# A change to a kernel

A Trainium2 kernel in raw Bass for eight cores. Each change is traced through the code before it is run; then its result is given, and at the end why.

## The inputs

The reference program's inputs, by name, type and shape, before any split over the cores:

~~~text
L0_attn_x: float32 [4, 1024, 128]
L0_attn_Wq: float32 [128, 128]
L0_attn_Wk: float32 [128, 128]
L0_attn_Wv: float32 [128, 128]
L0_attn_Wo: float32 [128, 128]
L0_attn_bo: float32 [128]
L0_attn_rel_emb: float32 [17]
L0_ffn_W_in: float32 [128, 128]
L0_ffn_b_in: float32 [128]
L0_ffn_W_gate: float32 [128, 8]
L0_ffn_b_gate: float32 [8]
L0_ffn_W1: float32 [8, 128, 512]
L0_ffn_b1: float32 [8, 512]
L0_ffn_W2: float32 [8, 512, 128]
L0_ffn_b2: float32 [8, 128]
L0_ffn_W_out: float32 [128, 128]
L0_ffn_b_out: float32 [128]
~~~

## The kernel

This version passes the check below. Parts that the changes do not touch are left out, as marked.

~~~python
from contextlib import ExitStack
import concourse.bass as bass
from concourse import mybir
F32 = mybir.dt.float32
BF16 = mybir.dt.bfloat16
I32 = mybir.dt.int32
ALU = mybir.AluOpType
ACT = mybir.ActivationFunctionType
AXX = mybir.AxisListType.X
P = 128
CORES = 8
BATCH = 4
SEQ = 1024
TILES = SEQ // P
QS = TILES // 2
CHUNK = 512
TPC = CHUNK // P
EXPERTS = 8
HID = 512
HT = HID // P
# ... lines 21 to 36 left out
def columns(*widths):
    at, out = 0, {}
    for name, n in widths:
        out[name] = slice(at, at + n)
# ... lines 41 to 44 left out
P1, P1_ALL = columns(("w_in", P), ("w_gate", EXPERTS), ("b_in", 1), ("b_gate", EXPERTS), ("b1", EXPERTS * HT),
# ... lines 46 to 66 left out
def build(nc, x, k1, p1, p2, w1, w2, out):
    ctx = ExitStack()
    with ctx:
        def sb(name, shape, dt=F32):
            return ctx.enter_context(nc.sbuf_tensor(name, shape, dt))
        def sem(name):
            return ctx.enter_context(nc.semaphore(name))
        PS = ctx.enter_context(nc.psum_tensor("PS", [P, 8, CHUNK], F32))
        bank = [PS[:, i, :] for i in range(8)]
        X = sb("X", [P, TILES, P])
# ... lines 77 to 86 left out
        w2_hi, w2_lo = (weights[:, k, :].rearrange("p (e t d) -> p e t d", e=EXPERTS, t=HT) for k in (2, 3))
        stage_km = sb("stage_km", [P, 2 * W_PART])
        stage = stage_km[:].rearrange("p (w n) -> p w n", w=2)
        w2_turned = stage[:, 1, :].rearrange("p (e t h) -> p e t h", e=EXPERTS, t=HT)
# ... lines 91 to 98 left out
        shared = sb("shared", [P, (EXPERTS + HT) * CHUNK])
        shared_at = [0]
        def part_of_shared(*shape):
# ... lines 102 to 104 left out
            first = shared_at[0]
            shared_at[0] += n
            return shared[:, first:first + n].rearrange(f"p ({' '.join(names)}) -> p {' '.join(names)}",
                                                        **dict(zip(names, shape)))
        mid32 = part_of_shared(HT, CHUNK)
        mid_hi, mid_lo = sb("mid_hi", [P, 2, HT, CHUNK], BF16), sb("mid_lo", [P, 2, HT, CHUNK], BF16)
# ... lines 111 to 124 left out
        Kfull = [sb("Kfull", [P, GROUPS, CHUNK], BF16), mid_hi[:, 0, :, :]]
        RING = 4
        shared_at[0] = 0
        T = part_of_shared(RING, 4, BAND)
        cs, turned = part_of_shared(2, CHUNK), part_of_shared(CHUNK)
        mxp = sb("mxp", [P, RING, 4, 3])
        M4 = sb("M4", [P, RING, P], BF16)
        nmax, nmr = sb("nmax", [P, RING, 4]), sb("nmr", [P, RING, 4])
        PT = sb("PT", [P, RING, 4, P])
        rec = sb("rec", [P, 4 * QS])
        ctxn = xnT[:, 1, :]
        s_x = [sem(f"x_loaded{c}") for c in range(2)]
        s_k1, s_p1, s_p2 = sem("constants_loaded"), sem("first_parameters_loaded"), sem("parameters_loaded")
        s_st1 = [sem(f"w1_staged{k}") for k in range(PIECES)]
        s_st2 = [sem(f"w2_staged{k}") for k in range(PIECES)]
        s_hi, s_lo = sem("w1_hi_ready"), sem("w1_lo_ready")
        s_fold, s_hi2, s_lo2 = sem("w2_folded"), sem("w2_hi_ready"), sem("w2_lo_ready")
        s_vc = sem("vector_chain")
        s_bf = sem("bf16_constants_ready")
        s_b2full, s_b2sum, s_b2hi, s_b2 = (sem("b2_" + n) for n in ("folded", "summed", "hi_ready", "ready"))
# ... lines 145 to 150 stand in the diff
                "lg_ready", "rt_d", "rt_e", "route_ready", "rT_full", "rT_ready", "b2_full", "b2_added",
                "up_full", "mid32_ready", "hi_act", "hi_dve", "lo_dve", "lo_pool", "dn_full", "added")}
        F = {1: ffn_semaphores(1), 2: ffn_semaphores(2)}
        a = {s_: sem("attn_" + s_) for s_ in (
            "xn_ready", "tr_full", "hi_ready", "lo_ready", "x_biased", "pr_full", "pr_hi", "pr_done", "k_ready",
            "k_first", "k_second", "v_full", "v_ready", "nmax_ready", "m_chain", "m4_ready", "nm_ready", "mt_full", "mt_done", "td_ready", "s_full",
            "exp_done", "pv_done", "cs_ready", "ctxn_ready",
            "o_full", "x_added")}
        b_full = [sem(f"attn_b_full{u}") for u in range(2)]
        b_free = [sem(f"attn_b_free{u}") for u in range(2)]
        block = ctx.enter_context(nc.Block())
        chain = [0]
        def gap(dve, ins):
            chain[0] += 1
            count = chain[0]
            ins.then_inc(s_vc, 1)
            yield
            dve.wait_ge(s_vc, count)
        def advance(steps, n):
            for _ in range(n):
                next(steps, None)
# ... lines 172 to 175 left out
        def wait_bank(pe, b):
            if reader[b] is not None:
                pe.wait_ge(*reader[b])
        def dve_layer_norm(dve, t0, tiles, xn_ready):
            ts = slice(t0, t0 + tiles)
            for t in range(t0, t0 + tiles):
                ins = dve.bn_stats(bn[:, t, :], X[:, t, :])
            yield from gap(dve, ins)
            for t in range(t0, t0 + tiles):
                ins = dve.bn_aggr(mv[:, t, :], bn[:, t, :])
            yield from gap(dve, ins)
            yield from gap(dve, dve.tensor_scalar(var_eps[:, ts], mv[:, ts, 1], LN_EPS, None, ALU.add))
            yield from gap(dve, dve.tensor_scalar(rstd[:].bitcast(I32)[:, ts], var_eps[:].bitcast(I32)[:, ts], -0.5, ROOT_GUESS,
                                        ALU.mult, ALU.add))
            for _ in range(NEWTON_STEPS):
                yield from gap(dve, dve.scalar_tensor_tensor(out=newton[:, ts], in0=rstd[:, ts], scalar=-0.5, in1=rstd[:, ts],
                                                   op0=ALU.mult, op1=ALU.mult))
                yield from gap(dve, dve.tensor_tensor(newton[:, ts], newton[:, ts], var_eps[:, ts], ALU.mult))
                yield from gap(dve, dve.scalar_tensor_tensor(out=rstd[:, ts], in0=newton[:, ts], scalar=1.5, in1=rstd[:, ts],
                                                   op0=ALU.add, op1=ALU.mult))
            for t in range(t0, t0 + tiles):
                dve.tensor_scalar(xn[:, t, :], X[:, t, :], mv[:, t, 0:1], rstd[:, t:t + 1],
                                  ALU.subtract, ALU.mult).then_inc(xn_ready, 1)
                yield
        def pe_transpose_tiles(pe, b, t0, tiles, xn_ready, seen, tr_full):
            wait_bank(pe, b)
            for k in range(tiles):
                pe.wait_ge(xn_ready, seen + k + 1)
                ins = pe.matmul(bank[b][:, P * k:P * (k + 1)], xn[:, t0 + k, :], ident, start=(k == 0), stop=True,
                                is_transpose=True, skip_group_check=True)
            ins.then_inc(tr_full, 1)
        PIECE = EPP * HID
        NEXT_PIECE = (0, 1, 4)
        def piece(k):
            return slice(k * PIECE, (k + 1) * PIECE)
# ... lines 211 to 213 left out
        def pool_w1_lo(pool, k):
            pool.wait_ge(s_hi, k + 1)
            for half in range(2):
                cols = slice(k * PIECE + half * PIECE // 2, k * PIECE + (half + 1) * PIECE // 2)
                ins = pool.tensor_tensor(weights[:, 1, cols], stage[:, 0, cols], weights[:, 0, cols], ALU.subtract)
# ... lines 219 to 221 left out
        def pe_fold(pe, e):
# ... lines 223 to 226 left out
            for ht in range(HT):
                ins = pe.matmul(bank[b][:, P * ht:P * (ht + 1)], w2_turned[:, e, ht, :], w_out, start=(ht == 0),
                                stop=True, skip_group_check=True)
            ins.then_inc(s_fold, 1)
            reader[b] = (s_lo2, e + 1)
        def act_fold(act, e):
            act.wait_ge(s_fold, e + 1)
            act.activation(w2_hi[:, e, :, :].rearrange("p t d -> p (t d)"), bank[fold_bank(e)], ACT.Identity,
                           scale=0.5).then_inc(s_hi2, 1)
        def dve_fold(dve, e):
            dve.wait_ge(s_hi2, e + 1)
            dve.scalar_tensor_tensor(out=w2_lo[:, e, :, :].rearrange("p t d -> p (t d)"), in0=bank[fold_bank(e)],
                                     scalar=0.5, in1=w2_hi[:, e, :, :].rearrange("p t d -> p (t d)"),
# ... lines 240 to 247 left out
            act.activation(b2_hi[:], b2o[:], ACT.Identity, scale=0.5).then_inc(s_b2hi, 1)
        def dve_fold_bias(dve):
            dve.wait_ge(s_b2full, 1)
            dve.tensor_tensor(b2o[:], bank[B2_BANK][0:PAIR, 0:P], b_out[0:PAIR, :], ALU.add).then_inc(s_b2sum, 1)
        def dve_fold_bias_lo(dve):
            dve.wait_ge(s_b2hi, 1)
            dve.scalar_tensor_tensor(out=b2_lo[:], in0=b2o[:], scalar=0.5, in1=b2_hi[:],
                                     op0=ALU.mult, op1=ALU.subtract).then_inc(s_b2, 1)
        CHUNKS = {1: ((0, TPC), (TPC, TPC)), 2: ((0, QS // 2), (QS // 2, QS // 2))}
        def tiles_of(n, c):
            t0, tiles = CHUNKS[n][c]
            return slice(t0, t0 + tiles)
        def tokens_of(n, c):
            t0, tiles = CHUNKS[n][c]
            return slice(P * t0, P * (t0 + tiles))
        def width_of(n, c):
# ... lines 264 to 271 stand in the diff
        def units_of(n, c, q, first, last):
            start = width_of(n, c) * (q % UNIT_BUFFERS[n])
            return mid32[:, first:last, start:start + width_of(n, c)]
        def wait_part(engine, n, kind, q, k):
            column = {"hi": 2, "lo": 3}[kind]
            who = PARTS[n][k][column]
            mine = [i for i, part in enumerate(PARTS[n]) if part[column] == who]
            engine.wait_ge(F[n][f"{kind}_{who}"], q * len(mine) + mine.index(k) + 1)
        def pe_ffn_transposes(pe, n, c):
            t0, tiles = CHUNKS[n][c]
            b = INPUT_BANKS[n, c][0]
            pe_transpose_tiles(pe, b, t0, tiles, F[n]["xn_ready"], normed(n, c) - tiles, F[n]["tr_full"])
            reader[b] = (F[n]["xnT_ready"], c + 1)
        def pe_ffn_hidden(pe, n, c):
            pe.wait_ge(F[n]["xnT_ready"], c + 1)
            b = INPUT_BANKS[n, c][1]
            wait_bank(pe, b)
            pe.matmul(bank[b][:, 0:width_of(n, c)], w_in, xnT[:, c, 0:width_of(n, c)], start=True,
                      stop=True).then_inc(F[n]["h_full"], 1)
            reader[b] = (F[n]["h32_ready"], c + 1)
        def pe_ffn_gate(pe, n, c):
            b = INPUT_BANKS[n, c][2]
            pe.wait_ge(F[n]["h32_ready"], c + 1)
            wait_bank(pe, b)
            for k in range(CHUNKS[n][c][1]):
                ins = pe.matmul(bank[b][:, EXPERTS * k:EXPERTS * (k + 1)], h32[:, c, P * k:P * (k + 1)],
                                w_gate, start=(k == 0), stop=True, skip_group_check=True)
            ins.then_inc(F[n]["lg_full"], 1)
            reader[b] = (F[n]["lg_ready"], c + 1)
        def ffn_pe(pe, n):
            f, CH = F[n], len(CHUNKS[n])
            def route_rows(c):
                t0, tiles = CHUNKS[n][c]
# ... lines 305 to 308 left out
                for k in range(tiles):
                    ins = pe.matmul(bank[7][0:PAIR, P * k:P * (k + 1)], route_pair[:, t0 + k, :], ident_bf[:],
                                    start=(k == 0), stop=True, skip_group_check=True)
                ins.then_inc(f["rT_full"], 1)
                reader[7] = (f["rT_ready"], c + 1)
            def bias_sum(c):
# ... lines 315 to 318 left out
                for k in range(CHUNKS[n][c][1]):
                    o, r = bank[6][:, P * k:P * (k + 1)], routeT[:, P * k:P * (k + 1)]
                    pe.matmul(o, r, b2_hi[:], start=(k == 0), stop=False, skip_group_check=True)
                    ins = pe.matmul(o, r, b2_lo[:], start=False, stop=True, skip_group_check=True)
                ins.then_inc(f["b2_full"], 1)
                reader[6] = (f["b2_added"], c + 1)
            def up(c, e):
                cols, width = tokens_of(n, c), width_of(n, c)
                if n == 1 and c == 0 and e % EPP == 0:
                    pe.wait_ge(s_lo, e // EPP + 1)
                if e == 0:
                    pe.wait_ge(f["hi_ready"], c + 1)
                    pe.wait_ge(f["lo_ready"], c + 1)
                for ht in range(HT):
                    i = (c * EXPERTS + e) * HT + ht
                    if i >= HT:
                        pe.wait_ge(f["hi_act" if n == 1 else "mid32_ready"], i + 1 - HT)
                    w_h, w_l = w1_hi[:, e, P * ht:P * (ht + 1)], w1_lo[:, e, P * ht:P * (ht + 1)]
                    pe.matmul(bank[ht][:, 0:width], w_h, t_hi[:, cols], start=True, stop=False)
                    pe.matmul(bank[ht][:, 0:width], w_h, t_lo[:, cols], start=False, stop=False)
# ... lines 339 to 359 stand in the diff
                pe.wait_ge(s_k1, 16)
                pe.wait_ge(s_p1, 16)
                pe_ffn_transposes(pe, n, 0)
                pe_ffn_hidden(pe, n, 0)
                pe_fold(pe, 0)
                pe_ffn_gate(pe, n, 0)
                pe_fold(pe, 1)
                pe_fold_bias(pe)
            for c in range(CH):
                for e in range(EXPERTS):
                    up(c, e)
                    if e == ROUTE_AT[n, c]:
                        route_rows(c)
                    if c and n == 1:
                        if e >= 5:
                            attn_pe_project(pe, 2 * (e - 5))
                    if e:
                        down(c, e - 1)
                    elif c:
                        down(0, EXPERTS - 1)
                    if n == 1 and c == 0 and e < EXPERTS - 2:
                        pe_fold(pe, e + 2)
                    if (n, c, e) == (1, 1, 3):
                        attn_pe_input(pe, 0)
                    if (n, c, e) == (2, 0, 1):
# ... lines 385 to 392 stand in the diff
            if n == 1:
                for i in BEHIND:
                    attn_pe_project(pe, i)
        def act_ffn_transposed(act, n, c):
            act.wait_ge(F[n]["tr_full"], c + 1)
            act.activation(xnT[:, c, 0:width_of(n, c)], bank[INPUT_BANKS[n, c][0]][:, 0:width_of(n, c)],
                           ACT.Identity).then_inc(F[n]["xnT_ready"], 1)
        def act_ffn_hidden_hi(act, n, c):
            act.wait_ge(F[n]["h32_ready"], c + 1)
            act.activation(t_hi[:, tokens_of(n, c)], h32[:, c, 0:width_of(n, c)],
                           ACT.Identity).then_inc(F[n]["hi_ready"], 1)
        def act_route_exp(act, n, c):
            ts = tiles_of(n, c)
            act.wait_ge(F[n]["rt_d"], c + 1)
            act.activation(rt2[:, ts], rt1[:, ts], ACT.Exp).then_inc(F[n]["rt_e"], 1)
        def ffn_act(act, n):
            f, CH = F[n], len(CHUNKS[n])
# ... lines 410 to 414 left out
                act.wait_ge(s_k1, 16)
                act.activation(ident_bf[:], ident, ACT.Identity)
                act.activation(neg_bf[:], neg, ACT.Identity).then_inc(s_bf, 1)
                act.wait_ge(s_p1, 16)
                act_ffn_transposed(act, n, 0)
                act_w1_hi(act, 0)
                act_ffn_hidden_hi(act, n, 0)
                act_fold(act, 0)
            for c in range(CH):
                for e in range(EXPERTS):
                    s, q = e % 2, c * EXPERTS + e
                    if n == 1 and c == 0 and e in NEXT_PIECE:
                        act_w1_hi(act, NEXT_PIECE.index(e) + 1)
                    if n == 1 and c == 0 and e < EXPERTS - 1:
                        act_fold(act, e + 1)
                    if e == ROUTE_AT[n, c] + 1:
# ... lines 431 to 437 stand in the diff
                            act_attention_weights(act, e)
                    if q >= 2:
                        act.wait_ge(f["dn_full"], q - 1)
                    width = width_of(n, c)
                    for k, (first, last, hi_by, _) in enumerate(PARTS[n]):
                        if q >= UNIT_BUFFERS[n]:
                            wait_part(act, n, "lo", q - UNIT_BUFFERS[n], k)
                        for ht in range(first, last):
                            act.wait_ge(f["up_full"], q * HT + ht + 1)
                            act.activation(units_of(n, c, q, ht, ht + 1)[:, 0, :], bank[ht][:, 0:width], ACT.Relu,
                                           bias=b1[:, HT * e + ht:HT * e + ht + 1]).then_inc(f["mid32_ready"], 1)
                            if n == 1:
                                act.activation(mid_hi[:, s, ht, 0:width], bank[ht][:, 0:width], ACT.Relu,
                                               bias=b1[:, HT * e + ht:HT * e + ht + 1]).then_inc(f["hi_act"], 1)
                        if n == 2 and hi_by == "act":
                            act.wait_ge(f["mid32_ready"], q * HT + last)
                            act.activation(mid_hi[:, s, first:last, 0:width], units_of(n, c, q, first, last),
# ... lines 455 to 465 stand in the diff
                            attn_act_input(act, 0)
                        if e >= 5:
                            attn_act_project(act, 2 * (e - 5))
                            attn_act_project(act, 2 * (e - 5) + 1)
            if n == 1:
                for i in BEHIND:
                    attn_act_project(act, i)
        def dve_ffn_hidden(dve, n, c):
            dve.wait_ge(F[n]["h_full"], c + 1)
            dve.tensor_scalar(h32[:, c, 0:width_of(n, c)], bank[INPUT_BANKS[n, c][1]][:, 0:width_of(n, c)], b_in, None,
                              ALU.add).then_inc(F[n]["h32_ready"], 1)
        def dve_ffn_hidden_lo(dve, n, c):
            cols = tokens_of(n, c)
            dve.wait_ge(F[n]["hi_ready"], c + 1)
            dve.tensor_tensor(t_lo[:, cols], h32[:, c, 0:width_of(n, c)], t_hi[:, cols],
                              ALU.subtract).then_inc(F[n]["lo_ready"], 1)
        def dve_ffn_gate(dve, n, c):
            tiles = CHUNKS[n][c][1]
            dve.wait_ge(F[n]["lg_full"], c + 1)
            dve.tensor_tensor(logits[:, tiles_of(n, c), :],
                              bank[INPUT_BANKS[n, c][2]][:, 0:tiles * EXPERTS].rearrange("p (t e) -> p t e", t=tiles),
                              b_gate.unsqueeze(1).to_broadcast([P, tiles, EXPERTS]),
                              ALU.add).then_inc(F[n]["lg_ready"], 1)
            dve.wait_ge(F[n]["lg_ready"], c + 1)
# ... lines 490 to 495 left out
        STEPS_TO_EXP = 12
        def route_weights(dve, n, c):
            ts = tiles_of(n, c)
            bc = [P, CHUNKS[n][c][1], EXPERTS]
            ordb = order.unsqueeze(1).to_broadcast(bc)
            lg, o1, o2, rm, rte = (v[:, ts, :] for v in (logits, oh1, oh2, rtmp, route))
            t1, t2, r1, r2 = (v[:, ts] for v in (top1, top2, rt1, rt2))
            yield from largest(dve, bc, ordb, lg, o1, t1, r1)
            yield from gap(dve, dve.scalar_tensor_tensor(out=rm, in0=o1, scalar=LOWEST, in1=lg,
                                                         op0=ALU.mult, op1=ALU.add))
            yield from largest(dve, bc, ordb, rm, o2, t2, r1)
            dve.tensor_tensor(r1, t2, t1, ALU.subtract).then_inc(F[n]["rt_d"], 1)
            yield
            dve.wait_ge(F[n]["rt_e"], c + 1)
            yield from gap(dve, dve.tensor_scalar(t1, r2, 1.0, None, ALU.add))
# ... lines 511 to 513 left out
            yield from gap(dve, dve.tensor_tensor(o2, o2, r2.unsqueeze(2).to_broadcast(bc), ALU.mult))
            yield from gap(dve, dve.tensor_tensor(rte, o1, o2, ALU.add))
            if n == 1 and c == 0:
                dve.wait_ge(s_zero, 1)
            yield from gap(dve, dve.tensor_copy(route_pair[:, ts, 0:EXPERTS], rte))
            dve.tensor_tensor(route_pair[:, ts, LOW_ROWS:PAIR], rte, route_pair[:, ts, 0:EXPERTS],
                              ALU.subtract).then_inc(F[n]["route_ready"], 1)
        def ffn_dve(dve, n):
            f, CH = F[n], len(CHUNKS[n])
            def parts(c, e, between, n_between):
                s, q = e % 2, c * EXPERTS + e
                if q >= 2:
                    dve.wait_ge(f["dn_full"], q - 1)
                width = width_of(n, c)
                for k, (first, last, hi_by, lo_by) in enumerate(PARTS[n]):
                    hi, lo = mid_hi[:, s, first:last, 0:width], mid_lo[:, s, first:last, 0:width]
                    units = units_of(n, c, q, first, last)
# ... lines 531 to 550 stand in the diff
                Xc = X[:, t0:t0 + tiles, :]
                dve.wait_ge(f["b2_full"], c + 1)
                dve.wait_ge(f["added"], c * EXPERTS + e)
                dve.tensor_tensor(Xc, bank[6][:, 0:P * tiles].rearrange("p (t d) -> p t d", t=tiles), Xc,
                                  ALU.add).then_inc(f["b2_added"], 1)
                dve.wait_ge(f["b2_added"], c + 1)
            if n == 1:
                dve.wait_ge(s_x[0], 16)
                finish(dve_layer_norm(dve, *CHUNKS[n][0], f["xn_ready"]))
                dve_ffn_hidden(dve, n, 0)
                dve_ffn_hidden_lo(dve, n, 0)
                dve_ffn_gate(dve, n, 0)
                dve_fold(dve, 0)
            points = sum(part[2:4].count("dve") for part in PARTS[n])
            small = route_weights(dve, n, 0) if n == 1 else iter(())
# ... lines 566 to 572 stand in the diff
                            dve_fold_bias(dve)
                            advance(small, STEPS_TO_EXP - 3)
                        if (c, e) == (0, 2):
                            dve.wait_ge(s_x[1], 16)
                            small = dve_layer_norm(dve, *CHUNKS[n][1], f["xn_ready"])
                        if (c, e) == (0, 6):
                            dve_ffn_hidden(dve, 1, 1)
                        if (c, e) == (0, 4):
                            small = table
                        if (c, e) == (0, 7):
                            dve_ffn_hidden_lo(dve, 1, 1)
                            dve_ffn_gate(dve, 1, 1)
                            small = route_weights(dve, 1, 1)
                        if (c, e) == (1, 1):
                            dve.wait_ge(f["added"], EXPERTS)
                            small = dve_layer_norm(dve, 0, TPC, a["xn_ready"])
                        if (c, e) == (1, 4):
                            small = table
                        if small is table:
                            pace = 1
                        elif (c, e) in ((1, 1), (1, 2)):
                            pace = 2
                    else:
# ... lines 596 to 608 stand in the diff
                        dve_fold(dve, e + 1)
# ... lines 610 to 623 stand in the diff
                        if e >= 5:
                            attn_dve_project(dve, 2 * (e - 5))
# ... lines 626 to 632 stand in the diff
                        add(0, EXPERTS - 1)
                    if (n, c) == (1, 1) and e >= 5:
                        attn_dve_project(dve, 2 * (e - 5) + 1)
            add(CH - 1, EXPERTS - 1)
            if n == 1:
                for i in BEHIND:
                    attn_dve_project(dve, i)
        def ffn_pool(pool, n):
            f, CH = F[n], len(CHUNKS[n])
            if n == 1:
                for k in range(PIECES):
                    pool_w1_lo(pool, k)
                for step in range(4):
                    pool_attention_weights(pool, step)
                for part in range(2):
                    attn_pool_keys(pool, KEYS[0], 2 * part, 2 * part + 2)
                return
            for c in range(CH):
                for e in range(EXPERTS):
                    s, q = e % 2, c * EXPERTS + e
                    first, last, width = *PARTS[n][0][0:2], width_of(n, c)
                    wait_part(pool, n, "hi", q, 0)
                    if q >= 2:
                        pool.wait_ge(f["dn_full"], q - 1)
                    pool.tensor_tensor(mid_lo[:, s, first:last, 0:width], units_of(n, c, q, first, last),
                                       mid_hi[:, s, first:last, 0:width], ALU.subtract).then_inc(f["lo_pool"], 1)
        def dve_band(dve):
# ... lines 660 to 663 left out
            for dist in range(CLIP):
                yield from gap(dve, dve.scalar_tensor_tensor(out=A[:, EDGE:], in0=shift[:, 144 + dist:144 + dist + P + CLIP],
                                                             scalar=rel_diff[:, dist:dist + 1], in1=A[:, EDGE:],
                                                             op0=ALU.mult, op1=ALU.add))
            yield from gap(dve, dve.tensor_scalar(A[:], A[:], rel[:, CLIP:CLIP + 1], None, ALU.add))
            dve.tensor_scalar(msk[:], neg, 0.0, None, ALU.is_lt)
            yield from gap(dve, dve.tensor_scalar(m2[:], A[:, P:], -1.0, 1.0, ALU.mult, ALU.add))
            yield from gap(dve, dve.tensor_tensor(m2[:], m2[:], msk[:], ALU.mult))
            yield from gap(dve, dve.tensor_tensor(A[:, P:], A[:, P:], m2[:], ALU.add))
            dve.tensor_copy(A0[:, P:], A[:, P:])
            yield from gap(dve, dve.tensor_scalar(keep[:], c1[:, K1["pad"]], -1.0, 1.0, ALU.mult, ALU.add))
            yield from gap(dve, dve.tensor_scalar(A0[:, 0:P], A[:, 0:P], keep[:], c1[:, K1["pad"]],
                                                  ALU.mult, ALU.add))
# ... lines 677 to 680 left out
        def act_attention_weights(act, step):
# ... lines 682 to 687 left out
            elif step == 1:
# ... lines 689 to 709 left out
        KEYS = [i for i, (what, _) in enumerate(PROJ) if what in (KEY_EVEN, KEY_ODD)]
# ... lines 711 to 722 left out
        def attn_dve_input(dve, chunk):
            cols = slice(CHUNK * chunk, CHUNK * (chunk + 1))
            dve.wait_ge(a["hi_ready"], chunk + 1)
            dve.tensor_tensor(t_lo[:, cols], bank[ATTN_INPUT_BANK[chunk]], t_hi[:, cols],
                              ALU.subtract).then_inc(a["lo_ready"], 1)
        def attn_pe_project(pe, i):
            what, g = PROJ[i]
            chunk = 1 if what == KEY_EVEN else 0
            cols = slice(CHUNK * chunk, CHUNK * (chunk + 1))
# ... lines 732 to 737 left out
            pe.matmul(bank[b], wa_hi[:, w, g, :], t_hi[:, cols], start=True, stop=False)
            pe.matmul(bank[b], wa_lo[:, w, g, :], t_hi[:, cols], start=False, stop=False)
            if i in (0, EVEN):
                pe.wait_ge(a["lo_ready"], chunk + 1)
            pe.matmul(bank[b], wa_hi[:, w, g, :], t_lo[:, cols], start=False, stop=True).then_inc(a["pr_full"], 1)
# ... lines 743 to 752 left out
        def attn_dve_project(dve, i):
# ... lines 754 to 756 left out
            if what in (FAR, NEAR):
                dst = QF[:, g, :] if what == FAR else QB[:, g, :]
                dve.scalar_tensor_tensor(out=dst, in0=hi, scalar=c1[:, K1["qlo"]], in1=src,
                                         op0=ALU.mult, op1=ALU.add).then_inc(a["pr_done"], 1)
                return
            lo = 0
            if what == KEY_EVEN:
                lo = P
                dve.scalar_tensor_tensor(out=keys_full(i)[:, 0:P], in0=hi[:, 0:P], scalar=c1[:, K1["klo0"]],
                                         in1=src[:, 0:P], op0=ALU.mult, op1=ALU.add)
            dve.scalar_tensor_tensor(out=keys_full(i)[:, lo:], in0=hi[:, lo:], scalar=c1[:, K1["klo"]],
                                     in1=src[:, lo:], op0=ALU.mult, op1=ALU.add).then_inc(a["pr_done"], 1)
# ... lines 769 to 771 left out
        def attn_pool_keys(pool, i, first=0, last=4):
# ... lines 773 to 776 left out
            for j in range(first, last):
# ... lines 778 to 780 left out
            if last == 4:
# ... lines 782 to 800 left out
        def attn_pe_values(pe, r):
            wait_bank(pe, value_bank(r))
            for k in range(TPC):
                tok = slice(P * (TPC * r + k), P * (TPC * r + k + 1))
                o = bank[value_bank(r)][:, P * k:P * (k + 1)]
                pe.matmul(o, t_hi[:, tok], wv_hi[:], start=(k == 0), stop=False, skip_group_check=True)
                pe.matmul(o, t_hi[:, tok], wv_lo[:], start=False, stop=False, skip_group_check=True)
                ins = pe.matmul(o, t_lo[:, tok], wv_hi[:], start=False, stop=True, skip_group_check=True)
# ... lines 809 to 828 left out
        HALVES = [(t, n, u) for t, (g, s) in enumerate(STAGES) for n in range(len(far_steps(s))) for u in range(2)]
        UNITS = [(t, kt) for t, (g, s) in enumerate(STAGES) for kt in range(2 * s + 2)]
        def lowered_by(t):
            return sum(s > 0 for _, s in STAGES[:t + 1])
        last_unit = [max(i for i, (t, _) in enumerate(UNITS) if t == st) for st in range(len(STAGES))]
# ... lines 834 to 838 left out
        def attention_events():
# ... lines 840 to 847 left out
            def values_before(last):
                nonlocal values_done
                while values_done < last:
                    values(values_done)
                    values_done += 1
            def values(i):
                ev.append(("PV", i))
                t = UNITS[i][0]
                if i == last_unit[t] and t % QS == QS - 1:
                    w = t // QS
                    ev.append(("CS", w))
                    if w != LAST_BLOCK:
                        small.extend((k + 2 * m + 1, step, w) for m, step in enumerate(("N", "O")))
# ... lines 861 to 870 left out
            while k <= len(HALVES) or ready or lowered is not None or lower is not None or small or late or norm or route:
# ... lines 872 to 876 left out
                if lowered is not None:
                    ready.extend(i for i, (st, _) in enumerate(UNITS) if st == lowered)
# ... lines 879 to 905 left out
                if norm:
                    norm -= 1
                    ev.append(("LN", norm))
                    if not norm:
                        small.extend((k + 2 * m + 1, step, 0) for m, step in enumerate(("FT", "FH", "FG")))
# ... lines 911 to 921 left out
        def pe_event(pe, kind, i):
            if kind == "B":
# ... lines 924 to 936 left out
                qs = slice(P * s, P * (s + 1))
                for j in (2 * u, 2 * u + 1):
                    if band:
                        pe.matmul(bank[j][:, far + P:far + BAND], ident_bf[:], neg_bf[:],
                                  start=True, stop=False, skip_group_check=True)
                    if far:
                        ins = pe.matmul(bank[j][:, 0:far], QF[:, g, qs], KM[:, g, j, k0:k1_],
                                        start=not band, stop=True, skip_group_check=True)
                    if band:
                        ins = pe.matmul(bank[j][:, far:far + BAND], QB[:, g, qs], KM[:, g, j, k1_:k1_ + BAND],
                                        start=False, stop=True, skip_group_check=True)
                ins.then_inc(b_full[u], 1)
            elif kind == "MP":
# ... lines 950 to 955 left out
                pe.matmul(bank[7][:, 0:P], ident_bf[:], QF[:, g, P * s:P * (s + 1)], start=True, stop=False,
                          skip_group_check=True)
                pe.matmul(bank[7][:, 0:P], M4[:, i % RING, :], ident_bf[:], start=False, stop=True,
                          skip_group_check=True).then_inc(a["mt_full"], 1)
                reader[7] = (a["mt_done"], n)
            elif kind == "S":
# ... lines 962 to 969 left out
                for j in range(4):
                    o = slice(P * j, P * (j + 1))
                    if kt >= 2 * s:
                        ins = pe.matmul(bk[:, o], T[:, t % RING, j, P * (kt - 2 * s):P * (kt - 2 * s + 1)], ident,
                                        start=(j == 0), stop=True, is_transpose=True, skip_group_check=True)
                    else:
                        ins = pe.matmul(bk[:, o], KM[:, g, j, P * kt:P * (kt + 1)], QF[:, g, P * s:P * (s + 1)],
                                        start=(j == 0), stop=True, skip_group_check=True)
                ins.then_inc(a["s_full"], 1)
                reader[4 + i % 2] = (a["exp_done"], i + 1)
            elif kind == "PV":
# ... lines 981 to 988 left out
                o = slice(P * (t % QS), P * (t % QS + 1))
                for j in range(4):
                    ins = pe.matmul(bank[6][32 * j:32 * (j + 1), o], vaug[:, (1 - kt % 2) * QS + kt // 2, 4 * g + j, :],
                                    PT[:, i % RING, j, :], start=(kt == 0), stop=(kt == 2 * s + 1),
                                    skip_group_check=True)
                ins.then_inc(a["pv_done"], 1)
                reader[6] = (a["cs_ready"], t // QS + 1)
            elif kind == "O":
# ... lines 997 to 999 left out
                for k, g, s in block_steps(i):
                    o = slice(P * (s % 2), P * (s % 2 + 1))
                    ins = pe.matmul(bank[b][:, o], ctxn[:, P * k:P * (k + 1)], wo[:, g, :], start=(k == 0),
                                    stop=(k >= QS // 2), skip_group_check=True)
                ins.then_inc(a["o_full"], 1)
                reader[b] = (a["x_added"], i + 1)
            elif kind == "FT":
                pe_ffn_transposes(pe, 2, 0)
            elif kind == "FH":
                pe_ffn_hidden(pe, 2, 0)
            elif kind == "FG":
                pe_ffn_gate(pe, 2, 0)
        def act_event(act, kind, i):
# ... lines 1013 to 1018 left out
            elif kind == "MA":
# ... lines 1020 to 1024 left out
            elif kind == "CS":
# ... lines 1026 to 1029 left out
            elif kind == "FTA":
                act_ffn_transposed(act, 2, 0)
            elif kind == "FHD":
                act_ffn_hidden_hi(act, 2, 0)
            elif kind == "RT" and i == ROUTE_ROUNDS // 2:
                act_route_exp(act, 2, 0)
        def pool_event(pool, kind, i):
            if kind == "M":
# ... lines 1038 to 1043 left out
                if STAGES[i][1]:
# ... lines 1045 to 1049 left out
                    pool.tensor_tensor(nmr[:, r, :], m4v[:, :, 24], m4v[:, :, 25], ALU.add).then_inc(a["nm_ready"], 1)
                    pool.wait_ge(a["nm_ready"], n)
                pool.tensor_tensor(T[:, r, :, :], T[:, r, :, :],
                                   lowest[:, r, :].unsqueeze(2).to_broadcast([P, 4, BAND]),
                                   ALU.add).then_inc(a["td_ready"], 1)
                if i < 4:
                    attn_pool_keys(pool, KEYS[-1], i, i + 1)
                if i == 4:
                    pool.wait_ge(a["xn_ready"], TPC)
                    pool.tensor_tensor(X[:, 0:QS, :], X[:, 0:QS, :], bo.unsqueeze(1).to_broadcast([P, QS, P]),
                                       ALU.add).then_inc(a["x_biased"], 1)
        first_route = route_weights(nc.vector, 2, 0)
        first_norm = dve_layer_norm(nc.vector, *CHUNKS[2][0], F[2]["xn_ready"])
# ... lines 1063 to 1072 left out
        def dve_event(dve, kind, i):
            if kind == "R":
# ... lines 1075 to 1077 left out
                js = slice(2 * u, 2 * u + 2)
# ... lines 1079 to 1096 left out
            elif kind == "M":
# ... lines 1098 to 1107 left out
            elif kind == "ND":
                finish(normalise(dve, i))
            elif kind == "OD":
# ... lines 1111 to 1116 left out
                Xq = X[:, slots[0]:slots[-1] + 1, :]
                dve.tensor_tensor(Xq, bank[block_bank(i)][:, 0:P * len(slots)].rearrange("p (t d) -> p t d", d=P), Xq,
                                  ALU.add).then_inc(a["x_added"], 1)
            elif kind == "LN":
                if i == NORM_ROUNDS - 1:
                    dve.wait_ge(a["x_added"], LAST_BLOCK // 2 + 1)
                if i:
                    advance(first_norm, NORM_PACE)
                else:
                    finish(first_norm)
            elif kind == "FHD":
                dve_ffn_hidden(dve, 2, 0)
            elif kind == "RT":
                if i:
                    advance(first_route, STEPS_TO_EXP // 2)
                else:
                    finish(first_route)
            elif kind == "FGD":
                dve_ffn_hidden_lo(dve, 2, 0)
# ... lines 1136 to 1157 left out
        def attention_dve(dve):
            dve.wait_ge(F[1]["added"], 2 * EXPERTS)
# ... lines 1160 to 1171 left out
                attn_pool_keys(pool, i)
            for kind, i in EVENTS:
                pool_event(pool, kind, i)
        @block.sync
        def _(sp):
            def load_x(c):
                sp.dma_start(X[:, TPC * c:TPC * (c + 1), :],
                             x[TPC * c:TPC * (c + 1)].rearrange("t p d -> p t d")).then_inc(s_x[c], 16)
            def load_experts(k):
                sp.dma_start(stage[:, 0, piece(k)], w1[:, piece(k)]).then_inc(s_st1[k], 16)
                sp.dma_start(stage[:, 1, piece(k)], w2[:, piece(k)]).then_inc(s_st2[k], 16)
            load_x(0)
            sp.dma_start(c1[:], k1).then_inc(s_k1, 16)
            sp.dma_start(par1[:], p1).then_inc(s_p1, 16)
            load_experts(0)
            load_x(1)
            load_experts(1)
# ... lines 1189 to 1199 stand in the diff
            pool.memset(M4[:], 0.0)
            pool.memset(vaug[:], 0.0).then_inc(s_zero, 1)
            pool.wait_ge(s_zero, 1)
            pool.memset(vaug[:, :, :, HD:HD + 1], 1.0).then_inc(s_one, 1)
            ffn_pool(pool, 1)
            attention_pool(pool)
            ffn_pool(pool, 2)
        @block.vector
        def _(dve):
            ffn_dve(dve, 1)
            attention_dve(dve)
            ffn_dve(dve, 2)
        @block.scalar
        def _(act):
            ffn_act(act, 1)
            attention_act(act)
# ... lines 1216 to 1221 left out
def kernel(**inputs):
# ... lines 1223 to 1236 left out
    p1 = np.concatenate([given("ffn_W_in"), given("ffn_W_gate"), given("ffn_b_in").reshape(P, 1),
                         rows(given("ffn_b_gate")), given("ffn_b1").reshape(EXPERTS * HT, P).T,
# ... lines 1239 to 1250 left out
    for core in range(CORES):
        b, odd = divmod(core, 2)
        tiles = [max(t - 1 + odd, 0) for t in stored]
        per_core.append({"x": np.ascontiguousarray(x[b][tiles]), "k1": consts(not odd), **shared})
# ... lines 1255 to 1261 left out
    for core in range(CORES):
# ... lines 1263 to 1265 left out
~~~

## The check

Each version is built for the chip and then run in the instruction-level simulator with its race detector on. The run must end, and the outputs must be finite and agree with the reference within bounds. A version can fail by a data race, a semaphore race, a deadlock, NaN or inf, wrong values, a read of memory that it has not written, or a refusal by the build. The simulator fills memory that was never written with NaN and refuses most reads of bytes that still belong to an earlier tile.

## Change 1, to the kernel above

~~~diff
--- before.py
+++ after.py
@@ -145,6 +145,7 @@
         s_zero, s_one = sem("zeros_ready"), sem("ones_ready")
         s_scale, s_scaled, s_ahi, s_aw = (sem("attention_" + n) for n in ("scale", "scaled", "hi", "weights_ready"))
         s_out = sem("stored")
+        s_first_tile, s_first_added = sem("last_first_tile_full"), sem("last_first_tile_added")
         def ffn_semaphores(n):
             return {s: sem(f"ffn{n}_{s}") for s in (
                 "xn_ready", "tr_full", "xnT_ready", "h_full", "hi_ready", "h32_ready", "lo_ready", "lg_full",
@@ -264,8 +265,9 @@
             return P * CHUNKS[n][c][1]
         def normed(n, c):
             return sum(tiles for _, tiles in CHUNKS[n][:c + 1])
-        ROUTE_AT = {(1, 0): 6, (1, 1): 1, (2, 0): 1, (2, 1): 2}
-        INPUT_BANKS = {(1, 0): (6, 7, 6), (1, 1): (4, 5, 6), (2, 0): (7, 7, 7), (2, 1): (4, 7, 6)}
+        ROUTE_AT = {(1, 0): 6, (1, 1): 1, (2, 0): 1, (2, 1): 3}
+        INPUT_BANKS = {(1, 0): (6, 7, 6), (1, 1): (4, 5, 6), (2, 0): (7, 7, 7), (2, 1): (5, 7, 6)}
+        INPUT_AT = {1: 4, 2: 5}
         PARTS = {1: ((0, 1, "act", "dve"), (1, 2, "act", "dve"), (2, 3, "act", "dve"), (3, 4, "act", "dve")),
                  2: ((0, 2, "act", "pool"), (2, 4, "dve", "dve"))}
         UNIT_BUFFERS = {1: 1, 2: 2}
@@ -339,21 +341,28 @@
                     pe.matmul(bank[ht][:, 0:width], w_l, t_hi[:, cols], start=False, stop=True).then_inc(f["up_full"], 1)
             def down(c, e):
                 s, q = e % 2, c * EXPERTS + e
+                last_of_all = (n, c, e) == (2, 1, EXPERTS - 1)
+                if last_of_all:
+                    wait_bank(pe, 7)
                 if n == 1 and c == 0:
                     pe.wait_ge(s_lo2, e + 1)
                 wait_bank(pe, 4 + s)
                 for k, (first, last, _, _) in enumerate(PARTS[n]):
                     wait_part(pe, n, "hi", q, k)
                     wait_part(pe, n, "lo", q, k)
-                    for ht in range(first, last):
-                        for t in range(CHUNKS[n][c][1]):
-                            o, cols = bank[4 + s][:, P * t:P * (t + 1)], slice(P * t, P * (t + 1))
-                            m_h, m_l = mid_hi[:, s, ht, cols], mid_lo[:, s, ht, cols]
-                            pe.matmul(o, m_h, w2_hi[:, e, ht, :], start=(ht == 0 and t == 0), stop=False,
-                                      skip_group_check=True)
-                            pe.matmul(o, m_h, w2_lo[:, e, ht, :], start=False, stop=False, skip_group_check=True)
-                            ins = pe.matmul(o, m_l, w2_hi[:, e, ht, :], start=False, stop=(ht == HT - 1),
-                                            skip_group_check=True)
+                    hts, ts = range(first, last), range(CHUNKS[n][c][1])
+                    by_tile = last_of_all and last == HT
+                    for ht, t in [(ht, t) for t in ts for ht in hts] if by_tile else [(ht, t) for ht in hts for t in ts]:
+                        b = 7 if last_of_all and t else 4 + s
+                        o, cols = bank[b][:, P * t:P * (t + 1)], slice(P * t, P * (t + 1))
+                        m_h, m_l = mid_hi[:, s, ht, cols], mid_lo[:, s, ht, cols]
+                        pe.matmul(o, m_h, w2_hi[:, e, ht, :], start=(ht == 0 and (t == 0 or last_of_all)), stop=False,
+                                  skip_group_check=True)
+                        pe.matmul(o, m_h, w2_lo[:, e, ht, :], start=False, stop=False, skip_group_check=True)
+                        ins = pe.matmul(o, m_l, w2_hi[:, e, ht, :], start=False, stop=(ht == HT - 1),
+                                        skip_group_check=True)
+                        if by_tile and (t, ht) == (0, HT - 1):
+                            ins.then_inc(s_first_tile, 1)
                 ins.then_inc(f["dn_full"], 1)
                 reader[4 + s] = (f["added"], q + 1)
             if n == 1:
@@ -385,8 +394,8 @@
                         pe_event(pe, "O", LAST_BLOCK)
                     if e == ROUTE_AT[n, c] + 1:
                         bias_sum(c)
-                    if c == 0 and 4 <= e <= 6:
-                        (pe_ffn_transposes, pe_ffn_hidden, pe_ffn_gate)[e - 4](pe, n, 1)
+                    if c == 0 and 0 <= e - INPUT_AT[n] <= 2:
+                        (pe_ffn_transposes, pe_ffn_hidden, pe_ffn_gate)[e - INPUT_AT[n]](pe, n, 1)
                     if c and n == 1 and e >= 5:
                         attn_pe_project(pe, 2 * (e - 5) + 1)
             down(CH - 1, EXPERTS - 1)
@@ -431,7 +440,7 @@
                         route_copy(c)
                     if n == 1 and c == 0 and e == 5:
                         act_ffn_transposed(act, 1, 1)
-                    if (n, c, e) in ((1, 0, 7), (2, 0, 6)):
+                    if (n, c, e) in ((1, 0, 7), (2, 0, 7)):
                         act_ffn_hidden_hi(act, n, 1)
                     if n == 1 and c == 1:
                         if e < 3:
@@ -455,11 +464,11 @@
                                            ACT.Identity).then_inc(f["hi_act"], 1)
                     if (n, c, e) == (1, 0, 0):
                         act_fold_bias(act)
-                    if (n, c, e) == (2, 0, 4):
+                    if (n, c, e) == (2, 0, 5):
                         act_ffn_transposed(act, 2, 1)
                     if (n, c, e) == (1, 0, 0):
                         act_route_exp(act, 1, 0)
-                    if (n, c, e) in ((1, 0, EXPERTS - 1), (2, 1, 0)):
+                    if (n, c, e) in ((1, 0, EXPERTS - 1), (2, 1, 1)):
                         act_route_exp(act, n, 1)
                     if n == 1 and c:
                         if e == 4:
@@ -531,20 +540,27 @@
                     if hi_by == "dve":
                         dve.wait_ge(f["mid32_ready"], q * HT + last)
                         dve.tensor_copy(hi, units).then_inc(f["hi_dve"], 1)
-                        advance(between, n_between)
                     if lo_by == "dve":
                         wait_part(dve, n, "hi", q, k)
                         dve.tensor_tensor(lo, units, hi, ALU.subtract).then_inc(f["lo_dve"], 1)
                         advance(between, n_between)
             def add(c, e):
                 q, (t0, tiles) = c * EXPERTS + e, CHUNKS[n][c]
-                dve.wait_ge(f["dn_full"], q + 1)
+                last_of_all = (n, c, e) == (2, 1, EXPERTS - 1)
+                if last_of_all:
+                    dve.wait_ge(s_first_tile, 1)
+                else:
+                    dve.wait_ge(f["dn_full"], q + 1)
                 if q:
                     dve.wait_ge(f["added"], q)
                 for k in range(tiles):
-                    ins = dve.scalar_tensor_tensor(out=X[:, t0 + k, :], in0=bank[4 + e % 2][:, P * k:P * (k + 1)],
+                    b = 7 if last_of_all and k else 4 + e % 2
+                    ins = dve.scalar_tensor_tensor(out=X[:, t0 + k, :], in0=bank[b][:, P * k:P * (k + 1)],
                                                    scalar=route[:, t0 + k, e:e + 1], in1=X[:, t0 + k, :],
                                                    op0=ALU.mult, op1=ALU.add)
+                    if last_of_all and k == 0:
+                        ins.then_inc(s_first_added, 1)
+                        dve.wait_ge(f["dn_full"], q + 1)
                 ins.then_inc(f["added"], 1)
             def add_bias(c, e):
                 t0, tiles = CHUNKS[n][c]
@@ -566,7 +582,7 @@
             table = dve_band(dve)
             for c in range(CH):
                 for e in range(EXPERTS):
-                    pace = 3 * n
+                    pace = 3
                     if n == 1:
                         if (c, e) == (0, 0):
                             pace = 1
@@ -596,13 +612,14 @@
                         if (c, e) == (0, 2):
                             dve.wait_ge(a["x_added"], LAST_BLOCK + 1)
                             small = dve_layer_norm(dve, *CHUNKS[2][1], F[2]["xn_ready"])
-                        if c == 0 and e in (2, 3):
-                            pace = 5
+                        pace = 6
                         if (c, e) == (0, 7):
+                            dve_ffn_hidden_lo(dve, 2, 1)
+                        if (c, e) == (1, 0):
                             dve_ffn_gate(dve, 2, 1)
                             small = route_weights(dve, 2, 1)
-                        if (c, e) in ((0, 7), (1, 0)):
-                            pace = 4
+                        if (c, e) == (1, 1):
+                            pace = STEPS_TO_EXP - 6
                         if (c, e) == (0, 0):
                             dve_event(dve, "ND", LAST_BLOCK)
                     if n == 1 and c == 0 and e < EXPERTS - 1:
@@ -610,14 +627,12 @@
                     parts(c, e, small, pace)
                     if (n, c, e) == (1, 0, 0):
                         dve_fold_bias_lo(dve)
-                    if (n, c, e) in ((1, 0, 1), (1, 0, 3), (1, 1, 0), (1, 1, 2), (1, 1, 7), (2, 0, 3), (2, 1, 1)):
+                    if (n, c, e) in ((1, 0, 1), (1, 0, 3), (1, 1, 0), (1, 1, 2), (1, 1, 7), (2, 0, 4), (2, 1, 2)):
                         finish(small)
                     if (n, c, e) == (2, 0, 1):
                         dve_event(dve, "OD", LAST_BLOCK)
-                    if (n, c, e) == (2, 0, 5):
+                    if (n, c, e) == (2, 0, 6):
                         dve_ffn_hidden(dve, 2, 1)
-                    if (n, c, e) == (2, 0, 6):
-                        dve_ffn_hidden_lo(dve, n, 1)
                     if (n, c) == (1, 1):
                         if e == 4:
                             attn_dve_input(dve, 0)
@@ -626,7 +641,11 @@
                     if e:
                         if (n, c, e) == (2, 1, 1):
                             add(0, EXPERTS - 1)
-                        add(c, e - 1)
+                        elif (n, c, e) == (2, 1, 2):
+                            add(1, 0)
+                            add(1, 1)
+                        else:
+                            add(c, e - 1)
                         if e == ROUTE_AT[n, c] + 1:
                             add_bias(c, e)
                     elif c and n == 1:
@@ -1189,11 +1208,15 @@
             sp.dma_start(par2[:], p2).then_inc(s_p2, 16)
             load_experts(2)
             load_experts(3)
-            for c, (t0, tiles) in enumerate(CHUNKS[2]):
-                sp.wait_ge(F[2]["added"], EXPERTS * (c + 1))
-                sp.dma_start(out[t0:t0 + tiles].rearrange("t p d -> p t d"),
-                             X[:, t0:t0 + tiles, :]).then_inc(s_out, 16)
-            sp.wait_ge(s_out, 16 * len(CHUNKS[2]))
+            first, last = CHUNKS[2]
+            sp.wait_ge(F[2]["added"], EXPERTS)
+            sp.dma_start(out[first[0]:first[0] + first[1]].rearrange("t p d -> p t d"),
+                         X[:, first[0]:first[0] + first[1], :]).then_inc(s_out, 16)
+            sp.wait_ge(s_first_added, 1)
+            sp.dma_start(out[last[0]], X[:, last[0], :]).then_inc(s_out, 16)
+            sp.wait_ge(F[2]["added"], 2 * EXPERTS)
+            sp.dma_start(out[last[0] + 1], X[:, last[0] + 1, :]).then_inc(s_out, 16)
+            sp.wait_ge(s_out, 16 * 3)
         @block.gpsimd
         def _(pool):
             pool.memset(route_pair[:], 0.0)
~~~

### Trace

1. Hunks in order.
- Two semaphores: `s_first_tile`, `s_first_added`.
- `ROUTE_AT[2,1]` goes 2→3, `INPUT_BANKS[2,1]` goes (4,7,6)→(5,7,6), and `INPUT_AT = {1: 4, 2: 5}` is new.
- `down`: for (2,1,7), token tile 1 goes to bank 7, the last part runs tile by tile, and `s_first_tile` is raised.
- PE input stages move to e=5,6,7 for n=2.
- ACT: `act_ffn_hidden_hi` moves to (2,0,7), `act_ffn_transposed` to (2,0,5), `act_route_exp` to (2,1,1).
- `parts`: the advance after the DVE high copy is removed. `add`: the last one is split over banks 5 and 7.
- Paces: 3 by default, 6 for n=2. `dve_ffn_hidden` is at (0,6), its lo at (0,7), gate and route at (1,0), finishes at (0,4) and (1,2).
- Adds: add(0,7) alone at (1,1), then add(1,0) and add(1,1) at (1,2).
- SP: three stores, of tiles 0–1, tile 2 and tile 3.

2. Is n=1 altered? `3 * n` was 3 and is 3. `INPUT_AT[1]` gives e=4,5,6 as before. Every n=1 entry of `PARTS` has `hi_by` "act", so the removed advance never ran there. `start=(ht == 0 and (t == 0 or last_of_all))` reduces to the old flag. The loop order for other calls is still ht outer, t inner. n=1 is unchanged.

3. Second layer norm, n=2. `CHUNKS[2]` is ((0,2),(2,2)). The generator is made at (0,2) after `x_added`, advances 6 in each of `parts(0,2)`, `(0,3)`, `(0,4)`, and `finish(small)` follows `parts(0,4)`. PE needs it at (0,5), after up(0,5) and down(0,4). Could DVE be waiting on PE's later work? `parts(0,4)` needs only up(0,4) and older downs. No cycle.

4. Transposes in bank 5 at PE (0,5). The last user is down(0,3), with reader (added, 4). add(0,3) stands in DVE's (0,4) and needs dn_full 4, from PE's (0,4). The reader becomes (xnT_ready, 2). ACT's transposed copy follows its parts for e=5, which need up(0,5), already before the transposes on PE. The next bank 5 writer is down(0,5) at PE (0,6), whose `wait_bank(pe, 4 + s)` waits xnT_ready 2. Had bank 4 been kept, its reader would have been add(0,4), so the switch to 5 fits the move. The destination `xnT[:, 1, :]` is also `ctxn`; its PE reader, event O, is at (2,0,1), and DVE waits for `x_added` before this norm. Closed.

5. Hidden at PE (0,6), bank 7. The earlier use is route_rows(0) at e=1, reader (rT_ready, 1), met by ACT's copy at e=2. DVE takes h_full 2 after `parts(0,6)`. PE reaches hidden after up(0,6) and down(0,5); the latter wants parts of q=5. ACT's `act_ffn_hidden_hi` at (0,7) waits h32_ready 2, from DVE's (0,6), which needs ACT only through (0,6). DVE's lo at (0,7) waits hi_ready 2, which ACT raises before its own parts. up(1,0) waits hi_ready 2 and lo_ready 2. `t_hi` and `t_lo` columns 256:512 are not read by up(0,*), whose `tokens_of(2,0)` is 0:256. Closed.

6. Gate at PE (0,7): h32_ready 2 is there. Bank 6 had reader (b2_added, 1) from e=2. DVE's gate moves to (1,0) and waits lg_full 2, and PE reaches that without DVE's (1,0). Then `dve.wait_ge(F[n]["lg_ready"], c + 1)` orders logits before routing.

7. Does routing reach `rt_d` in time? In n=2 only the second part has `lo_by` "dve", so each expert gives one advance. (1,0): 6 steps. (1,1): `STEPS_TO_EXP - 6` = 6, total 12 = `STEPS_TO_EXP`. The body of `largest` is left out. The two calls, one gap and the `rt_d` step total 12 if each call has 5 steps; `advance(first_route, STEPS_TO_EXP // 2)` before ACT's midpoint exp uses the same constant. `rt_d` 2 is therefore issued within DVE's parts(1,1). ACT waits for it after its parts(1,1), when all mid32_ready values for q=9 are out, so DVE can get there. DVE's step 13, in parts(1,2), waits rt_e 2, coming from ACT before its (1,2) parts. `finish` then gives route_ready 2. No cycle.

8. Adds around the boundary. PE: (1,0) down(0,7) on bank 5 needs added 6 (DVE (0,6)); (1,1) down(1,0) on bank 4 needs added 7 (DVE (0,7)); (1,2) down(1,1) on bank 5 needs added 8, add(0,7) at DVE (1,1). DVE's parts(1,2) needs dn_full 9, which is down(1,0). Then add(1,0) takes dn_full 9 and add(1,1) takes dn_full 10 with added 9. down(1,2) at PE (1,3) wants added 9. Each comes from an earlier position. Is `route` ready for add(1,0)? `finish(small)` stands before it, and its gaps wait on the write of `rte`. add(1,1) is not repeated: at e=3 the call is add(1,2), giving added 11.

9. route_rows(1) at PE (1,3) waits for route_ready 2, from DVE (1,2), which needs up(1,2) and down(1,0) only. ACT's copy is at (1,4), bias_sum at PE (1,4) after down(1,3). DVE's `add_bias(1,4)` waits added 8+4=12; add(1,3) just made it 12. Bank 6 had reader (lg_ready, 2), long met. Some waits inside `route_rows` and `bias_sum` are left out, but their text is unaltered and both moved later together with ACT and DVE.

10. Removed advance in `parts`: does the lo subtraction lose its order after the copy? `wait_part(dve, n, "hi", q, k)` still waits on hi_dve q+1 before the subtract. Closed.

11. Last down, q=15, s=1. `wait_bank(pe, 7)` waits rT_ready 2; `wait_bank(pe, 5)` waits added 14. Part 0: order (0,0),(0,1),(1,0),(1,1), with t=0 in bank 5 columns 0:128 and t=1 in bank 7 columns 128:256. By the Trainium skill's PSUM page, a first matmul with the start flag clears the bits of its whole bank on the 32-partition quadrants it writes, here all four. Each bank gets exactly one start, at ht=0, and no other group is open in either. Stale bits in bank 7 are thus cleared. Part 1 has last=4=HT: order (2,0),(3,0),(2,1),(3,1). The third matmul of (3,0) raises `s_first_tile`; that of (3,1) raises dn_full 16. They are different instructions.

12. Could DVE's first read collide with PE? After `s_first_tile` all remaining matmuls write bank 7. The increment sits on a matmul, and the Trainium skill's TensorE page says matmuls complete in program order, so all bank 5 writes are done. DVE reads bank 5 for k=0, then waits dn_full 16 before k=1 reads bank 7 columns 128:256. No bank is shared at once. Each instruction has one PSUM input, which is legal.

13. `X` in the last add: `added` ≥ 15 precedes both instructions, so add(1,6) is visible. k=0 raises `s_first_added`; k=1 raises added 16. `ins` is rebound in the loop, so the final increment lands on k=1.

14. Stores. SP waits added 8 for tiles 0–1 (bias included, ordered by b2_added), `s_first_added` for tile 2, and added 16 for tile 3. The regions read while DVE still writes are other tiles: the tile 2 store overlaps only the write of tile 3. `out[last[0]]` and `X[:, 2, :]` are both [128,128]. `s_out` totals 48, and the only wait is 48, which no subset of the three can meet. SP's earlier loads stay ahead.

15. Space: no buffer is added. Two semaphores join a set whose printed names stay below the 256 on the core, of which some are reserved.

16. The riskiest new access is DVE's read of bank 5 at `s_first_tile` while matmuls are still running; it closes on `b = 7 if last_of_all and t else 4 + s` with the tile-major order of the last part. The next risk is the exact 12-step count, with `largest` left out; too few steps would deadlock ACT and DVE. Nothing printed leads to a failure, so the forecast is a pass.

Verdict before the run: it passes the check (chance of passing: 90 in 100).

### Result

The version passed the check. It also gave the right result on a Trainium2 chip.

## Why change 1 passed

A near version failed with a data race:

~~~text
PsumBankConflict: PSUM bank conflict (core 0): DVE READ(PS) and the earlier PE WRITE(PS) both use PSUM bank 5, partitions 0-31, and nothing orders them: the earlier instruction is PE instruction #2585 and engine DVE is only synchronized with PE instructions through #2579.
Prior Instruction I-5664 :  PE Matmult out=[dt.float32@PS_set+2688:[[4096, 128], [1, 128]]] in=[dt.bfloat16@weights_set+12160:[[16384, 128], [1, 128]], dt.bfloat16@mid_lo_set+3712:[[4096, 128], [1, 128]]] start_tensor_calc=False stop_tensor_calc=True tile_size=(128, 128) tile_position=(0, 0)  update:S[ffn2_dn_full]++1
[cut]
~~~

From that version to this one:

~~~diff
--- before.py
+++ after.py
@@ -343,4 +343,6 @@
                 s, q = e % 2, c * EXPERTS + e
                 last_of_all = (n, c, e) == (2, 1, EXPERTS - 1)
+                if last_of_all:
+                    wait_bank(pe, 7)
                 if n == 1 and c == 0:
                     pe.wait_ge(s_lo2, e + 1)
@@ -352,7 +354,8 @@
                     by_tile = last_of_all and last == HT
                     for ht, t in [(ht, t) for t in ts for ht in hts] if by_tile else [(ht, t) for ht in hts for t in ts]:
-                        o, cols = bank[4 + s][:, P * t:P * (t + 1)], slice(P * t, P * (t + 1))
+                        b = 7 if last_of_all and t else 4 + s
+                        o, cols = bank[b][:, P * t:P * (t + 1)], slice(P * t, P * (t + 1))
                         m_h, m_l = mid_hi[:, s, ht, cols], mid_lo[:, s, ht, cols]
-                        pe.matmul(o, m_h, w2_hi[:, e, ht, :], start=(ht == 0 and t == 0), stop=False,
+                        pe.matmul(o, m_h, w2_hi[:, e, ht, :], start=(ht == 0 and (t == 0 or last_of_all)), stop=False,
                                   skip_group_check=True)
                         pe.matmul(o, m_h, w2_lo[:, e, ht, :], start=False, stop=False, skip_group_check=True)
@@ -552,5 +555,6 @@
                     dve.wait_ge(f["added"], q)
                 for k in range(tiles):
-                    ins = dve.scalar_tensor_tensor(out=X[:, t0 + k, :], in0=bank[4 + e % 2][:, P * k:P * (k + 1)],
+                    b = 7 if last_of_all and k else 4 + e % 2
+                    ins = dve.scalar_tensor_tensor(out=X[:, t0 + k, :], in0=bank[b][:, P * k:P * (k + 1)],
                                                    scalar=route[:, t0 + k, e:e + 1], in1=X[:, t0 + k, :],
                                                    op0=ALU.mult, op1=ALU.add)
~~~

The version most easily breaks in the last expert's add. DVE starts reading after `dve.wait_ge(s_first_tile, 1)`, while PE still owes the matmuls of token tile 1. What keeps it right is `b = 7 if last_of_all and t else 4 + s`, with the matching `b = 7 if last_of_all and k else 4 + e % 2` in `add`. DVE reads bank 5 for k=0 while PE writes only bank 7, and bank 7 is read only after `dn_full` 16.

The near version kept both tiles in bank 5. Its message names a DVE read of bank 5 against the PE matmul that updates `ffn2_dn_full`, with DVE synchronised only through #2579, six instructions before #2585. Six is 2 values of `ht` (2 and 3) × 3 matmuls of tile 1, so #2579 fits the matmul that raises `s_first_tile`. The columns were disjoint, yet the PSUM page's rule is per bank × quadrant, not per address, and the message applies it.

Moving tile 1 also needed `start=(ht == 0 and (t == 0 or last_of_all))`, because bank 7 then holds its own group and must clear its own written-bits. The change also adds `wait_bank(pe, 7)`, which waits for the last reader of bank 7; `bias_sum`, earlier on PE, already uses the `routeT` which that reader makes, so the wait may repeat one in the lines left out. Neither omission was run.

The trace in hindsight. The forecast was right. Step 12 decided it: after `s_first_tile` only bank 7 is written, and bank 7 is read only after `dn_full` 16. Step 11 supports it with the start flags and the bank waits. Step 7 rested on the left-out body of `largest`, inferring 5 steps per call from `STEPS_TO_EXP = 12`; the passing run settles that routing does not deadlock. Step 9 rested on left-out waits in `route_rows` and `bias_sum`, which the simulator's pass and the correct chip result also cover. The near message confirms the danger named in step 16.

To carry over. When a consumer is released before its producer's last matmul, check that every matmul still to come writes another PSUM bank or quadrant than the one being read, or waits for that read, and that a group moved to a new bank has its own start flag and a wait for that bank's last reader.
